# A change to a kernel

A Trainium2 kernel in raw Bass. Each change is traced through the code before it is run; then its result is given, and at the end why.

## The inputs

From the reference program:

~~~python
kernel_name = 'mk_flamingo_gated_d2_seqx_r8_1ddd31'
~~~

The reference program's inputs, by name, type and shape:

~~~text
x: float32 [8, 256, 256]
ctx_2048: float32 [8, 64, 256]
mask_1xSxS2_ff0: float32 [1, 256, 64]
g_xattn: float32 [2]
g_ffn: float32 [2]
L0_xattn_Wq: float32 [256, 2048]
L0_xattn_bq: float32 [2048]
L0_xattn_Wk: float32 [256, 512]
L0_xattn_bk: float32 [512]
L0_xattn_Wv: float32 [256, 512]
L0_xattn_bv: float32 [512]
L0_xattn_Wo: float32 [2048, 256]
L0_xattn_qn_w: float32 [128]
L0_xattn_kn_w: float32 [128]
L0_ffn_wq: float32 [256, 2048]
L0_ffn_bq: float32 [2048]
L0_ffn_wk: float32 [256, 2048]
L0_ffn_bk: float32 [2048]
L0_ffn_wv: float32 [256, 2048]
L0_ffn_bv: float32 [2048]
L0_ffn_wo: float32 [2048, 256]
L0_ffn_bo: float32 [256]
L0_ffn_ln1_w: float32 [256]
L0_ffn_ln1_b: float32 [256]
L0_ffn_ln2_w: float32 [256]
L0_ffn_ln2_b: float32 [256]
L0_ffn_w_gate: float32 [256, 4]
L0_ffn_we1: float32 [4, 256, 256]
L0_ffn_be1: float32 [4, 256]
L0_ffn_we2: float32 [4, 256, 256]
L0_ffn_be2: float32 [4, 256]
L1_xattn_wq: float32 [256, 2048]
L1_xattn_wk: float32 [256, 512]
L1_xattn_wv: float32 [256, 512]
L1_xattn_wo: float32 [2048, 256]
L1_xattn_wk_ctx: float32 [256, 512]
L1_xattn_wv_ctx: float32 [256, 512]
L1_xattn_q_norm_w: float32 [128]
L1_xattn_k_norm_w: float32 [128]
L1_ffn_gate_w: float32 [704, 256]
L1_ffn_up_w: float32 [704, 256]
L1_ffn_down_w: float32 [256, 704]
L1_ffn_gate_s: float32 [704]
L1_ffn_up_s: float32 [704]
L1_ffn_down_s: float32 [256]
~~~

## The kernel

This version passes the check below. Parts that the changes do not touch are left out, as marked.

~~~python
from collections import namedtuple
from contextlib import ExitStack
import numpy as np
import concourse.bass as bass
from concourse import mybir
F32 = mybir.dt.float32
F32R = mybir.dt.float32r
ALU = mybir.AluOpType
ACT = mybir.ActivationFunctionType
AX = mybir.AxisListType
P = 128
B, S, D = 8, 256, 256
SC = 64
T = S // P
KD = D // P
HD = 128
NH, NKV = 16, 4
G = 4
HG = NH // G
GW = HG * HD
E = 4
NI = G * B
FM = 6
FW = FM * P
# ... lines 25 to 30 stand in the diff
RowNorm = namedtuple("RowNorm", "stats inverse rows turn")
def ds(i, n=1):
    return bass.ds(i, n)
def pos(n):
    return max(n, 0) if isinstance(n, int) else n
# ... lines 36 to 42 left out
def build(nc, d, out, spill, stop=99):
    ctx = ExitStack()
    with ctx:
# ... lines 46 to 55 left out
        def sb(name, shape, dt=F32, where=ctx):
            return where.enter_context(nc.sbuf_tensor(name, shape, dt))
        pA = psum("pA", [P, 2, 512])
        pT = psum("pT", [P, 2, 512])
        pS = psum("pS", [P, 2, 512])
        pO = psum("pO", [P, 512])
        pF = psum("pF", [P, 512])
        R = sb("R", [P, B * T, D])
        XTh = sb("XTh", [P, KD, B * S], F32R)
        XTl = sb("XTl", [P, KD, B * S], F32R)
        Wh = [sb(f"Wh{k}", [P, n], F32R) for k, n in enumerate((8 * CW_F0, WSLOT))]
        Wl = [sb(f"Wl{k}", [P, n], F32R) for k, n in enumerate((8 * CW_F0, WSLOT))]
# ... lines 68 to 93 left out
        def split(pool, raw_in, split_hi, split_done, cw, step, s, slot):
# ... lines 95 to 100 left out
            pool.tensor_tensor(Wl[slot][:, ds(col, cw)], raw, hi.bitcast(F32),
                               ALU.subtract).then_inc(split_done, 1)
# ... lines 103 to 116 left out
        before = sb("before", [P, E, E])
        def row_norm(name, scope, xn=None, first=0, keep=0):
# ... lines 119 to 195 left out
        def first_high(e, b, xa):
            e.activation(XTh[:, :, columns(b)], xa, ACT.Copy).then_inc(n1["hi"], 1)
# ... lines 198 to 205 left out
        def low_w(pool, split_hi, split_done, cw, step, s, slot):
            at = ds((step % 8) * cw, cw)
            pool.wait_ge(split_hi, step + 1)
            pool.tensor_tensor(Wl[slot][:, at], RAW[:, s, 0:cw], Wh[slot][:, at].bitcast(F32),
                               ALU.subtract).then_inc(split_done, 1)
        def three(e, o, ah, al, bh, bl, first, last):
            e.matmul(o, ah, bh, start=first, stop=False)
            e.matmul(o, ah, bl, start=False, stop=False)
            return e.matmul(o, al, bh, start=False, stop=last)
# ... lines 215 to 217 left out
        def folded(e, q, step, s):
# ... lines 219 to 221 left out
            e.tensor_tensor(RAW[:, s, 0:n], RAW[:, s, 0:n], q0[:, s, 0:n], ALU.subtract).then_inc(q["fold"], 1)
# ... lines 223 to 226 left out
        def folded_high(e, q, step, s, slot):
# ... lines 228 to 232 left out
            e.activation(Wh[slot][:, ds(c * CW_X0, CW_X0)], RAW[:, s, 0:CW_X0], ACT.Copy).then_inc(q["hi"], 1)
# ... lines 234 to 244 left out
        def first_stage(name, q, norm, xn, cT, wkv, kb, ss, KTh, KTl, VT, Ah, Al, bk, bv, wcol, mask):
# ... lines 246 to 280 left out
            def pe(e):
# ... lines 282 to 299 left out
                def weights_of(h):
# ... lines 301 to 303 left out
                    key_weights(e, 0, h, KTh, KTl, pT[:, h % 2, :]).then_inc(q["ap"], 1)
                def norm_tr(b):
                    e.wait_ge(q["one"], 1)
# ... lines 307 to 329 left out
            def act(e):
                def squares(c):
# ... lines 332 to 345 left out
                def take_keys(c):
                    e.wait_ge(q["t"], c + 1)
                    e.activation(KTh[:, :, c * P:(c + 1) * P], pT[:, c % 2, :].rearrange("p (h n) -> p h n", h=NKV),
                                 ACT.Copy, scale=wcol[:, 2:3]).then_inc(q["te"], 1)
                def weights_high(h):
                    e.wait_ge(q["ap"], h + 1)
                    e.activation(of_head(Ah, h), by_batch(pT[:, h % 2, :]), ACT.Copy).then_inc(q["ah"], 1)
                def high(b):
                    e.wait_ge(q["tr"], b + 1)
                    e.activation(XTh[:, :, columns(b)], halves_of(bank(b)), ACT.Copy).then_inc(q["nhi"], 1)
# ... lines 356 to 387 left out
            def dve(e):
# ... lines 389 to 398 left out
                def low(b):
                    e.wait_ge(q["nhi"], b + 1)
                    e.tensor_tensor(XTl[:, :, columns(b)], halves_of(bank(b)), XTh[:, :, columns(b)].bitcast(F32),
                                    ALU.subtract).then_inc(q["nlo"], 1)
                def keys_low(c):
                    e.wait_ge(q["te"], c + 1)
# ... lines 405 to 408 left out
                def weights_low(h):
                    e.wait_ge(q["ah"], h + 1)
                    e.tensor_tensor(of_head(Al, h), by_batch(pT[:, h % 2, :]), of_head(Ah, h).bitcast(F32),
                                    ALU.subtract).then_inc(q["al"], 1)
# ... lines 413 to 437 left out
            def pool(e):
                def inverse(c):
                    e.wait_ge(q["sq"], c + 1)
                    e.tensor_scalar(ss[:, c, :], ss[:, c, :], 1.0 / HD, 1e-6, ALU.mult, ALU.add).then_inc(q["p"], 1)
# ... lines 442 to 449 left out
                e.memset(xn[:, :, :, 0:1], 1.0).then_inc(q["one"], 1)
# ... lines 451 to 513 left out
        def cross_attention_0():
# ... lines 515 to 545 left out
            PT = sb("x0_PT", [P, 2, 2, S], F32, x0)
            VSh = sb("x0_VSh", [P, P], F32R, x0)
            VSl = sb("x0_VSl", [P, P], F32R, x0)
# ... lines 549 to 579 left out
            def pool(e):
                def vs(i):
# ... lines 582 to 586 left out
                    e.tensor_tensor(VSl[:, :], src, VSh[:, :].bitcast(F32), ALU.subtract).then_inc(q["vs"], 1)
# ... lines 588 to 720 left out
            def act(e):
# ... lines 722 to 726 left out
                def squares(i, s, t):
# ... lines 728 to 849 left out
        def self_attention(name, scope, w_here, cw_here, w_next, cw_next):
            NQ, NT = 6, 4
            SW, OFF, WID, MASK = 3 * P, (0, P), (P, S), (slice(P, S), slice(0, S))
# ... lines 853 to 857 left out
            qT = sb(name + "_qT", [P, 2, HG, S], F32, scope)
            kT = sb(name + "_kT", [P, 2, HG, S], F32, scope)
            V = sb(name + "_V", [P, 2, T, GW], F32, scope)
# ... lines 861 to 864 left out
            PT = sb(name + "_PT", [P, 2, SW], F32, scope)
            OTh = sb(name + "_OTh", [P, 2, HG, S], F32R, scope)
            OTl = sb(name + "_OTl", [P, 2, HG, S], F32R, scope)
# ... lines 868 to 878 left out
            turns = []
# ... lines 880 to 884 left out
            place = {x: c for c, x in enumerate(turns)}
            def at_p(i, h):
                return place["p", i, h]
# ... lines 888 to 901 left out
            def pe(e):
# ... lines 903 to 924 left out
                def p_tr(i, h):
                    c = at_p(i, h)
                    e.wait_ge(q["pn"], HG * i + h + 1)
                    e.wait_ge(q["te"], pos(c - 1))
# ... lines 929 to 932 left out
                def attend(i, h):
                    e.wait_ge(q["te"], at_p(i, h) + 1)
                    e.wait_ge(q["ot"], HG * i + h)
                    if h == 0:
                        e.wait_ge(q["taken"], NQ * i + NQ)
                    v = slice(h * HD, (h + 1) * HD)
                    e.matmul(pO[:, 0:S], V[:, i % 2, 0, v], PT[:, h % 2, 0:S], start=True, stop=False)
                    e.matmul(pO[:, P:S], V[:, i % 2, 1, v], PT[:, h % 2, S:S + P], start=False, stop=True
                             ).then_inc(q["pv"], 1)
                def out_proj(i, t):
                    g = i // 8
                    e.wait_ge(q["ot"], HG * i + HG)
# ... lines 945 to 953 left out
                def first_tr(b):
                    c = place["first", b]
                    e.wait_ge(q["te"], c - 1)
                    first_turn(e, b, xn1, pT[:, c % 2, :]).then_inc(q["tr"], 1)
                def norm_tr(b):
                    c = place["norm", b]
                    e.wait_ge(q["te"], c - 1)
                    norm.turn(e, b, pT[:, c % 2, :]).then_inc(q["tr"], 1)
                def logits(b):
                    c = place["gate", b]
                    e.wait_ge(q["te"], c)
# ... lines 965 to 982 left out
                for i in range(NI):
                    j, k = i + 1, i + 2
                    one, two = j < NI, k < NI
# ... lines 986 to 1034 left out
            def act(e):
# ... lines 1036 to 1050 left out
                def p_ev(i, h):
                    c = at_p(i, h)
                    e.wait_ge(q["tr"], c + 1)
                    e.wait_ge(q["pv"], pos(HG * i + h - 1))
                    e.activation(PT[:, h % 2, :], pT[:, c % 2, 0:SW], ACT.Copy).then_inc(q["te"], 1)
                def exp(i, h):
                    e.wait_ge(q["sct"], HG * i + h + 1)
                    for t in range(T):
                        x = PB[:, h, OFF[t]:OFF[t] + WID[t]]
                        ins = e.activation(x, x, ACT.Exp, scale=-1.0, bias=nm[:, h, t:t + 1],
                                           accum_out=sm[:, h, t:t + 1])
# ... lines 1062 to 1068 left out
                def o_ev(i, h):
                    e.wait_ge(q["pv"], HG * i + h + 1)
                    e.wait_ge(q["f"], pos(i - 1))
                    e.activation(OTh[:, i % 2, h, :], pO[:, 0:S], ACT.Copy).then_inc(q["oth"], 1)
                def first_ev(b):
# ... lines 1074 to 1076 left out
                    first_affine(e, xa1, pT[:, c % 2, :]).then_inc(q["te"], 1)
# ... lines 1078 to 1085 left out
                def norm_ev(b):
# ... lines 1087 to 1092 left out
                    ins.then_inc(q["te"], 1)
                def norm_high(b):
                    e.wait_ge(q["te"], place["norm", b] + 1)
                    e.activation(XTh[:, :, columns(b)], xa[:, b % 2], ACT.Copy).then_inc(q["nhi"], 1)
                def logits_ev(b):
                    c = place["gate", b]
                    e.wait_ge(q["tr"], c + 1)
                    e.activation(lgs[:, T * b:T * b + T, :], pT[:, c % 2, 0:T * E].rearrange("p (t e) -> p t e", t=T),
                                 ACT.Copy).then_inc(q["te"], 1)
# ... lines 1102 to 1111 left out
                for i in range(NI):
                    j, k = i + 1, i + 2
                    one, two = j < NI, k < NI
# ... lines 1115 to 1128 left out
                    if 1 <= i <= 4:
                        e.wait_ge(q["te"], place["first", i + 3] + 1)
# ... lines 1131 to 1161 left out
            def dve(e):
                e.wait_ge(q["const"], 96)
                def take(i, n):
# ... lines 1165 to 1173 left out
                    else:
# ... lines 1175 to 1177 left out
                        e.wait_ge(q["pv"], pos(HG * (i - 1)))
                        e.tensor_tensor(V[:, i % 2, n - 4, :], pA[:, n % 2, :], bv[:, g % 2, :], ALU.add
                                        ).then_inc(q["taken"], 1)
                def soft(i, h):
                    e.wait_ge(q["sc"], HG * i + h + 1)
                    if i:
                        e.wait_ge(q["tr"], at_p(i - 1, h) + 1)
# ... lines 1185 to 1194 left out
                def o_low(i, h):
                    e.wait_ge(q["oth"], HG * i + h + 1)
                    e.tensor_tensor(OTl[:, i % 2, h, :], pO[:, 0:S], OTh[:, i % 2, h, :].bitcast(F32),
                                    ALU.subtract).then_inc(q["ot"], 1)
# ... lines 1199 to 1223 left out
                def norm_rows(b):
                    if b >= 2:
                        e.wait_ge(q["tr"], place["norm", b - 2] + 1)
# ... lines 1227 to 1229 left out
                def norm_low(b):
                    e.wait_ge(q["nhi"], b + 1)
                    e.tensor_tensor(XTl[:, :, columns(b)], xa[:, b % 2], XTh[:, :, columns(b)].bitcast(F32),
                                    ALU.subtract).then_inc(q["nlo"], 1)
# ... lines 1234 to 1242 left out
                for i in range(NI):
                    j, k = i + 1, i + 2
                    one, two = j < NI, k < NI
# ... lines 1246 to 1259 left out
                    if i < 4:
                        if i:
                            e.wait_ge(q["tr"], place["first", i + 3] + 1)
# ... lines 1263 to 1269 left out
                    o_low(i, 2)
                    if i:
                        add_out(i - 1)
                    if one:
# ... lines 1274 to 1285 left out
                    if one:
# ... lines 1287 to 1289 left out
                    o_low(i, 3)
# ... lines 1291 to 1299 left out
            def pool(e):
                e.wait_ge(q["const"], 96)
                def rotate(i, n):
                    m, g = NT * i + n, i // 8
                    y = sw[:, n, :, :]
                    x = (kT if n % 2 else qT)[:, i % 2, 2 * (n // 2):2 * (n // 2) + 2, :]
# ... lines 1306 to 1325 left out
        def feed_up(e, i, m):
            c = FM * i + m
            e.wait_ge(ff_up["h"], pos(c - 1))
            for j, at in ((0, 0), (1, KD * FW)):
                o = pA[:, m % 2, j * S:(j + 1) * S]
                for k in range(KD):
                    w = slice(at + k * FW + m * P, at + k * FW + (m + 1) * P)
                    xh, xl = XTh[:, k, i * S:(i + 1) * S], XTl[:, k, i * S:(i + 1) * S]
                    e.matmul(o, Wh[1][:, w], xh, start=(k == 0), stop=False)
# ... lines 1335 to 1341 stand in the diff
            NU, NT = 3, 3
            WKV = KD * GW
            t2 = sb("x1_t2", [P, T, GW], F32, scope)
# ... lines 1345 to 1360 stand in the diff
                j = [i + 1] * (i + 1 < NI)
                turns += [("p", i, 0), ("p", i, 1)] + [("q", x, n) for x in j for n in (0, 1)] + [("p", i, 2)]
                turns += [("q", x, 2) for x in j] + [("norm", i - 26)] * (i >= 26) + [("p", i, 3)]
            place = {x: c for c, x in enumerate(turns)}
            def at_qk(i, n):
# ... lines 1366 to 1371 stand in the diff
            def halves(x, swap=False):
                v = x.rearrange("p (a d) -> p a d", a=2)
                return v[:, ::-1, :] if swap else v
            def table(x, t):
                return bc(halves(x[:, t, :]), 1, HG)
            def proj_kv(e, i):
# ... lines 1378 to 1381 left out
                for t in range(T):
                    for k in range(KD):
                        cc = slice(WKV + k * 2 * HD, WKV + (k + 1) * 2 * HD)
                        ins = three(e, pA[:, NU * i % 2, t * 2 * HD:(t + 1) * 2 * HD], x_part(XTh, i, k, t),
                                    x_part(XTl, i, k, t), Wh[(g + 1) % 2][:, cc], Wl[(g + 1) % 2][:, cc],
                                    k == 0, k == KD - 1)
                ins.then_inc(q["proj"], 1)
            def proj_q(e, i, t):
# ... lines 1390 to 1394 left out
                else:
                    e.wait_ge(q["tk"], i + 1)
                for k in range(KD):
                    cc = slice(k * GW, (k + 1) * GW)
                    ins = three(e, pA[:, (NU * i + 1 + t) % 2, :], x_part(XTh, i, k, t), x_part(XTl, i, k, t),
                                Wh[(g + 1) % 2][:, cc], Wl[(g + 1) % 2][:, cc], k == 0, k == KD - 1)
# ... lines 1401 to 1407 stand in the diff
                                      ident[:, :])
# ... lines 1409 to 1426 stand in the diff
                for h in range(HG):
                    x = pA[:, (NU * i + 1 + t) % 2, h * HD:(h + 1) * HD]
                    ins = e.activation(x, x, ACT.Square, accum_out=ssq[:, t, h:h + 1])
                ins.then_inc(q["tq"], 1)
            def q_ev(e, i, t):
                c = at_qk(i, t)
                e.wait_ge(q["tr"], c + 1)
                e.wait_ge(q["sc"], HG * i)
                e.activation(qT[:, :, t * P:(t + 1) * P], pT[:, c % 2, :].rearrange("p (h n) -> p h n", h=HG),
                             ACT.Copy).then_inc(q["te"], 1)
            def k_ev(e, i):
                c = at_qk(i, 2)
                e.wait_ge(q["tr"], c + 1)
                e.wait_ge(q["sc"], pos(HG * (i - 1)))
                e.activation(kT[:, i % 2, SC:SC + S], pT[:, c % 2, 0:S], ACT.Copy).then_inc(q["te"], 1)
            def take_q(e, i, t):
# ... lines 1443 to 1447 left out
                if i:
                    e.wait_ge(q["tr"], at_qk(i - 1, t) + 1)
                e.tensor_tensor(heads(QR[:, t, :]), heads(b), table(cosT, t), ALU.mult).then_inc(q["rot"], 1)
            def rotate_k(e, i):
                e.wait_ge(q["rk"], i + 1)
                if i >= 2:
                    e.wait_ge(q["tr"], at_qk(i - 2, 2) + 1)
                x = pA[:, NU * i % 2, :].rearrange("p (t a n) -> p t a n", t=T, a=2)
                for t in range(T):
# ... lines 1457 to 1464 stand in the diff
                e.wait_ge(q["sc"], pos(HG * (i - 1)))
                e.tensor_copy(kT[:, i % 2, :].rearrange("p (a n) -> p a n", n=SC)[:, ::5, :],
                              bc(KT[:, g, b * SC:(b + 1) * SC], 1, 2))
            def inverse_norm_k(e, i):
                e.wait_ge(q["kv"], i + 1)
                e.tensor_scalar(ssk[:, :], ssk[:, :], 1.0 / HD, 1e-6, ALU.mult, ALU.add).then_inc(q["rka"], 1)
                e.wait_ge(q["rka"], i + 1)
                e.tensor_tensor(ssk[:, :], ssk[:, :], mhalf[:, 0:T], ALU.pow).then_inc(q["rk"], 1)
            def sum_k(e, i):
                e.wait_ge(q["tk"], i + 1)
                e.tensor_tensor(KR[:, i % 2, :, :], KR[:, i % 2, :, :], tk[:, i % 2, :, :], ALU.add
                                ).then_inc(q["rope"], 1)
            def sum_q(e, i, t):
                e.wait_ge(q["rot"], T * i + t + 1)
                e.tensor_tensor(QR[:, t, :], QR[:, t, :], t2[:, t, :], ALU.add).then_inc(q["rope"], 1)
            def inverse_norms_q(e, i):
                e.wait_ge(q["tq"], T * i + T)
                e.wait_ge(q["sct"], pos(HG * (i - 1)))
                a = nrq[:, i % 2].rearrange("p t h -> p (t h)")
                e.tensor_scalar(a, ssq[:, :, :].rearrange("p t h -> p (t h)"), HD * 1e-6, None, ALU.add
                                ).then_inc(q["rqa"], 1)
                e.wait_ge(q["rqa"], i + 1)
# ... lines 1487 to 1511 stand in the diff
            def sp(e):
                for i in range(NI):
# ... lines 1514 to 1521 left out
            def pe(e):
                def scores(i, h):
                    e.wait_ge(q["te"], at_qk(i, 2) + 1)
                    e.wait_ge(q["sct"], pos(HG * i + h - 1))
                    e.matmul(pS[:, h % 2, 0:SC + P], qT[:, h, 0:P], kT[:, i % 2, SC + P:2 * SC + S],
                             start=True, stop=True)
                    e.matmul(pS[:, h % 2, SC + P:2 * SC + P + S], qT[:, h, P:S], kT[:, i % 2, 0:SC + S],
                             start=True, stop=True).then_inc(q["sc"], 1)
# ... lines 1530 to 1567 stand in the diff
                    e.wait_ge(q["tk"], NI)
                    e.wait_ge(q["split"], NI - 2)
                    e.wait_ge(q["nlo"], 1)
                    feed_up(e, 0, m)
                scores(0, 0)
                proj_q(e, 1, 0)
                scores(0, 1)
                proj_q(e, 1, 1)
                for i in range(NI):
                    j, k = i + 1, i + 2
                    one, two = j < NI, k < NI
                    p_tr(i, 0)
                    scores(i, 2)
                    if two:
# ... lines 1582 to 1588 stand in the diff
                        q_tr(e, j, 0)
# ... lines 1590 to 1596 stand in the diff
                    else:
# ... lines 1598 to 1604 stand in the diff
                        proj_q(e, k, 0)
                    if i >= 26:
                        norm_tr(i - 26)
                    p_tr(i, 3)
                    if one:
# ... lines 1610 to 1616 stand in the diff
            def act(e):
# ... lines 1618 to 1625 stand in the diff
                        x = PB[:, h, OFF[t]:OFF[t] + WID[t]]
                        ins = e.activation(x, x, ACT.Exp, scale=-1.0, bias=nm[:, h, t:t + 1],
                                           accum_out=sm[:, h, t:t + 1])
                    ins.then_inc(q["ex"], 1)
                def normalise(i, h):
                    e.wait_ge(q["rs"], HG * i + h + 1)
                    for t in range(T):
# ... lines 1633 to 1642 stand in the diff
                    e.wait_ge(q["f"], pos(i - 1))
                    high_w(e, raw_in, q["hi"], cw_next if g == G - 1 else cw_here, i, i % 2, g % 2)
                def norm_ev(b):
                    c = place["norm", b]
                    e.wait_ge(q["tr"], c + 1)
                    e.wait_ge(q["nlo"], b)
                    e.activation(xa, pT[:, c % 2, :].rearrange("p (k n) -> p k n", k=KD), ACT.Copy
                                 ).then_inc(q["te"], 1)
                    e.wait_ge(q["te"], c + 1)
                    e.activation(XTh[:, :, columns(b)], xa, ACT.Copy).then_inc(q["nhi"], 1)
                exp(0, 0)
                squares(e, 1, 0)
                normalise(0, 0)
                exp(0, 1)
                squares(e, 1, 1)
                for i in range(NI):
                    j, k = i + 1, i + 2
                    one, two = j < NI, k < NI
                    p_ev(i, 0)
                    normalise(i, 1)
# ... lines 1663 to 1681 stand in the diff
                    if i >= 26:
                        norm_ev(i - 26)
                    p_ev(i, 3)
                    if one:
                        normalise(j, 0)
                    if two:
# ... lines 1688 to 1694 stand in the diff
                e.activation(unused[:, :], mhalf[:, 0:1], ACT.Silu)
                phase_end(e, name)
            def dve(e):
                def soft(i, h):
# ... lines 1699 to 1701 left out
                    if i:
                        e.wait_ge(q["tr"], at_p(i - 1, h) + 1)
                    for t in range(T):
                        x = slice(OFF[t], OFF[t] + WID[t])
                        ins = e.tensor_tensor_reduce(PB[:, h, x], pS[:, h % 2, x], mask[:, x],
                                                     nrq[:, i % 2, t, h:h + 1], 1e38, ALU.add, ALU.min,
                                                     nm[:, h, t:t + 1])
                    ins.then_inc(q["sct"], 1)
                def recip(i, h):
# ... lines 1711 to 1720 stand in the diff
                    r = R[:, T * (i % 8):T * (i % 8) + T, :]
                    e.scalar_tensor_tensor(r, pF[:, :].rearrange("p (t n) -> p t n", t=T), tanhg[:, 2:3], r,
                                           ALU.mult, ALU.add).then_inc(q["acc"], 1)
                def norm_rows(b):
                    if b >= 2:
                        e.wait_ge(q["tr"], place["norm", b - 2] + 1)
# ... lines 1727 to 1730 left out
                take_q(e, 1, 0)
                recip(0, 0)
                soft(0, 1)
                take_q(e, 1, 1)
                recip(0, 1)
                for i in range(NI):
                    j, k = i + 1, i + 2
# ... lines 1738 to 1766 stand in the diff
                add_out(NI - 1)
                phase_end(e, name)
            def pool(e):
                e.memset(half[:, :], 0.0).then_inc(q["vz"], 1)
                for t in range(T):
                    e.wait_ge(q["vz"], t + 1)
                    e.memset(half[t * SC:(t + 1) * SC, t:t + 1], 1.0).then_inc(q["vz"], 1)
# ... lines 1774 to 1784 stand in the diff
                def norm_low(b):
                    e.wait_ge(q["nhi"], b + 1)
                    e.tensor_tensor(XTl[:, :, columns(b)], xa, XTh[:, :, columns(b)].bitcast(F32),
                                    ALU.subtract).then_inc(q["nlo"], 1)
# ... lines 1789 to 1818 left out
        def experts(scope, head, KT, VC, kn, tables, mask):
            name = "moe"
            NM = D // P
            NB = B * T
            NU = B * E
            W2 = E * KD * D
            xsp = sb("moe_xs", [P, 2, T, D], F32, scope)
# ... lines 1826 to 1830 left out
            xn = sb("n3_xn", [P, 2, T, D], F32, scope)
# ... lines 1832 to 1841 left out
            b2 = sb("moe_b2", [P, E * D], F32, scope)
            cT = head.t2
            wk, wv = head.QR, head.qT[:, :, :].rearrange("p (k a) n -> p k (a n)", k=KD)
            kb = VC[:, 0:4, :]
            ss = sb("c1_ss", [P, 4, NKV], F32, scope)
            wrow = head.KR[:, :, :, :].rearrange("p u t n -> p (u t) n")
            unused = sb("moe_unused", [P, 1], F32, scope)
            cosT, sinT, cosk, sink = tables
# ... lines 1850 to 1876 left out
            def pe(e):
# ... lines 1878 to 1909 left out
                def norm_tr(b):
                    e.wait_ge(q["nlo"], b)
                    norm.turn(e, b, pF[:, :]).then_inc(q["ntr"], 1)
# ... lines 1913 to 1939 left out
            def act(e):
                def context_squares(x):
# ... lines 1942 to 1944 left out
                    for h in range(NKV):
                        ins = e.activation(wrow[:, h, :], kb[:, x, h * HD:(h + 1) * HD], ACT.Square,
                                           accum_out=ss[:, x, h:h + 1])
                    ins.then_inc(q["csq"], 1)
                def context_t_ev(x):
                    e.wait_ge(q["ct"], x + 1)
                    e.activation(KT[:, :, x * P:(x + 1) * P], pO[:, :].rearrange("p (h n) -> p h n", h=NKV),
                                 ACT.Copy, scale=kn[:, 0:1]).then_inc(q["cte"], 1)
# ... lines 1953 to 1959 left out
                def norm_high(b):
                    e.wait_ge(q["ntr"], b + 1)
                    e.activation(XTh[:, :, columns(b)], by_half(pF[:, :]), ACT.Copy).then_inc(q["nhi"], 1)
# ... lines 1963 to 1999 left out
            def dve(e):
# ... lines 2001 to 2036 left out
                def low(c):
                    e.wait_ge(q["hhi"], c + 1)
                    e.tensor_tensor(HMl[:, c % 4], bank(c).rearrange("p (m n) -> p m n", m=NM),
                                    HMh[:, c % 4].bitcast(F32), ALU.subtract).then_inc(q["hlo"], 1)
# ... lines 2041 to 2074 left out
                def norm_low(b):
                    e.wait_ge(q["nhi"], b + 1)
                    e.tensor_tensor(XTl[:, :, columns(b)], by_half(pF[:, :]), XTh[:, :, columns(b)].bitcast(F32),
                                    ALU.subtract).then_inc(q["nlo"], 1)
                def context_copy(x):
                    e.wait_ge(q["ck"], x + 1)
                    e.tensor_copy(kb[:, x, :], pO[:, :]).then_inc(q["ckb"], 1)
                def context_norm(x):
                    e.wait_ge(q["crk"], x + 1)
                    v = kb[:, x, :].rearrange("p (h d) -> p h d", h=NKV)
                    e.tensor_tensor(v, v, bc(ss[:, x, :], 2, HD), ALU.mult).then_inc(q["ckn"], 1)
# ... lines 2086 to 2116 left out
            def pool(e):
                def context_inverse(x):
                    e.wait_ge(q["csq"], x + 1)
                    e.tensor_scalar(ss[:, x, :], ss[:, x, :], 1.0 / HD, 1e-6, ALU.mult, ALU.add).then_inc(q["cp"], 1)
# ... lines 2121 to 2163 left out
        def feed_forward(scope):
# ... lines 2165 to 2183 left out
            def pe(e):
                def norm_tr(b):
                    norm.turn(e, b, pT[:, b % 2, :]).then_inc(q["tr"], 1)
# ... lines 2187 to 2224 left out
            def dve(e):
# ... lines 2226 to 2229 left out
                def low(b):
                    e.wait_ge(q["nhi"], b - 5)
                    e.tensor_tensor(XTl[:, :, columns(b)], pT[:, b % 2, :].rearrange("p (k n) -> p k n", k=KD),
                                    XTh[:, :, columns(b)].bitcast(F32), ALU.subtract).then_inc(q["nlo"], 1)
# ... lines 2234 to 2259 left out
            def pool(e):
# ... lines 2261 to 2264 left out
                def body(i, s, _):
                    for m in range(FM):
# ... lines 2267 to 2271 left out
                        e.tensor_tensor(HDl[:, s, m, :], HDf[:, m % 2, :], HDh[:, s, m, :].bitcast(F32),
                                        ALU.subtract).then_inc(q["hl"], 1)
# ... lines 2274 to 2443 left out
~~~

## The check

Each version is built for the chip and then run in the instruction-level simulator with its race detector on. The run must end, and the outputs must be finite and agree with the reference within bounds. A version can fail by a data race, a semaphore race, a deadlock, NaN or inf, wrong values, a read of memory that it has not written, or a refusal by the build. The simulator fills memory that was never written with NaN and refuses most reads of bytes that still belong to an earlier tile.

## Change 1, to the kernel above

~~~diff
--- before.py
+++ after.py
@@ -25,6 +25,7 @@
 WSLOT = 2 * KD * FW + FM * D
 CW_X0, CW_F0, CW_MOE, CW_X1, CW_FF = 384, 512, 512, 320, WSLOT // 8
 HB = B // 2
+PR = HG // 2
 NEG = -1e30
 H2 = HD // 2
 Phase = namedtuple("Phase", "sync gpsimd scalar vector tensor")
@@ -1335,7 +1336,7 @@
                     e.matmul(o, Wh[1][:, w], xl, start=False, stop=False)
                     ins = e.matmul(o, Wl[1][:, w], xh, start=False, stop=(k == KD - 1))
             ins.then_inc(ff_up["gu"], 1)
-        Head = namedtuple("Head", "q QR qT kT V KR nrq at_p at_qk place proj_kv proj_q q_tr k_tr take_kv squares q_ev k_ev "
+        Head = namedtuple("Head", "q QR qT kT Vh Vl KR nrq at_p at_qk bank_free place proj_kv proj_q q_tr k_tr take_kv squares q_ev k_ev "
                           "take_q rotate_k context_keys inverse_norm_k sum_k sum_q inverse_norms_q t2")
         def cross_head(scope, KT, tables):
             cosT, sinT, cosk, sink = tables
@@ -1345,16 +1346,16 @@
             QR = sb("x1_QR", [P, T, GW], F32, scope)
             KR = sb("x1_KR", [P, 2, T, HD], F32, scope)
             tk = sb("x1_tk", [P, 2, T, HD], F32, scope)
-            sk = sb("x1_sk", [P, T, HD], F32, scope)
             ssq = sb("x1_ssq", [P, T, HG], F32, scope)
             nrq = sb("x1_nrq", [P, 2, T, HG], F32, scope)
             ssk = sb("x1_ssk", [P, T], F32, scope)
             qT = sb("x1_qT", [P, HG, S], F32, scope)
             kT = sb("x1_kT", [P, 2, 2 * SC + S], F32, scope)
-            V = sb("x1_V", [P, 3, T, HD], F32, scope)
+            Vh = sb("x1_Vh", [P, 3, T, HD], F32R, scope)
+            Vl = sb("x1_Vl", [P, 3, T, HD], F32R, scope)
             names = ("nhi", "nlo", "raw0", "raw1", "hi", "split", "proj", "kv", "tk", "tq", "rot", "rka", "rk", "rope", "rqa",
                      "rqb", "rq", "tr", "te", "sc", "sct", "ex", "rs", "pn", "pv", "oth", "ot", "f", "acc",
-                     "vz", "vs")
+                     "vz", "vs", "vsf", "vsh", "pl")
             q = {x: lasting_sem("x1_" + x) for x in names}
             turns = [("q", 0, 0), ("q", 0, 1), ("q", 0, 2)]
             for i in range(NI):
@@ -1366,6 +1367,10 @@
                 return place["q", i, n]
             def at_p(i, h):
                 return place["p", i, h]
+            def bank_free(e, c):
+                e.wait_ge(q["te"], pos(c - 1))
+                if c >= 2 and turns[c - 2][0] == "p":
+                    e.wait_ge(q["pl"], HG * turns[c - 2][1] + turns[c - 2][2] + 1)
             def heads(x, swap=False):
                 v = x.rearrange("p (h a d) -> p h a d", a=2, d=H2)
                 return v[:, :, ::-1, :] if swap else v
@@ -1401,7 +1406,7 @@
                 ins.then_inc(q["proj"], 1)
             def q_tr(e, i, t):
                 c = at_qk(i, t)
-                e.wait_ge(q["te"], pos(c - 1))
+                bank_free(e, c)
                 e.wait_ge(q["rope"], NT * i + 2 + t)
                 for h in range(HG):
                     ins = e.transpose(pT[:, c % 2, h * P:(h + 1) * P], QR[:, t, h * HD:(h + 1) * HD],
@@ -1409,18 +1414,18 @@
                 ins.then_inc(q["tr"], 1)
             def k_tr(e, i):
                 c = at_qk(i, 2)
-                e.wait_ge(q["te"], pos(c - 1))
+                bank_free(e, c)
                 e.wait_ge(q["rope"], NT * i + 1)
                 for t in range(T):
                     ins = e.transpose(pT[:, c % 2, (1 - t) * P:(2 - t) * P], KR[:, i % 2, t, :], ident[:, :])
                 ins.then_inc(q["tr"], 1)
             def take_kv(e, i):
                 e.wait_ge(q["proj"], NU * i + 1)
-                e.wait_ge(q["pv"], pos(HG * (i - 2)))
+                e.wait_ge(q["pv"], pos(PR * (i - 2)))
                 x = pA[:, NU * i % 2, :].rearrange("p (t a n) -> p t a n", t=T, a=2)
                 for t in range(T):
-                    e.activation(sk[:, t, :], x[:, t, 0, :], ACT.Square, accum_out=ssk[:, t:t + 1])
-                e.activation(V[:, i % 3, :, :], x[:, :, 1, :], ACT.Copy).then_inc(q["kv"], 1)
+                    e.activation(tk[:, i % 2, t, :], x[:, t, 0, :], ACT.Square, accum_out=ssk[:, t:t + 1])
+                e.activation(Vh[:, i % 3, :, :], x[:, :, 1, :], ACT.Copy).then_inc(q["kv"], 1)
             def squares(e, i, t):
                 e.wait_ge(q["rot"], T * i + t + 1)
                 e.wait_ge(q["rqa"], i)
@@ -1457,8 +1462,9 @@
                     r = ssk[:, t:t + 1]
                     e.scalar_tensor_tensor(halves(KR[:, i % 2, t, :]), halves(x[:, t, 0, :]), r,
                                            halves(cosk[:, t, :]), ALU.mult, ALU.mult)
-                    ins = e.scalar_tensor_tensor(halves(tk[:, i % 2, t, :]), halves(x[:, t, 0, :], True), r,
-                                                 halves(sink[:, t, :]), ALU.mult, ALU.mult)
+                    e.scalar_tensor_tensor(halves(tk[:, i % 2, t, :]), halves(x[:, t, 0, :], True), r,
+                                           halves(sink[:, t, :]), ALU.mult, ALU.mult)
+                ins = e.tensor_tensor(Vl[:, i % 3, :, :], x[:, :, 1, :], Vh[:, i % 3, :, :].bitcast(F32), ALU.subtract)
                 ins.then_inc(q["tk"], 1)
             def context_keys(e, i):
                 g, b = i // 8, i % 8
@@ -1487,25 +1493,28 @@
                 e.tensor_tensor(a, a, mhalf[:, :], ALU.pow).then_inc(q["rqb"], 1)
                 e.wait_ge(q["rqb"], i + 1)
                 e.tensor_scalar(a, a, -1.0, None, ALU.mult).then_inc(q["rq"], 1)
-            return Head(q, QR, qT, kT, V, KR, nrq, at_p, at_qk, place, proj_kv, proj_q, q_tr, k_tr, take_kv, squares, q_ev,
+            return Head(q, QR, qT, kT, Vh, Vl, KR, nrq, at_p, at_qk, bank_free, place, proj_kv, proj_q, q_tr, k_tr, take_kv, squares, q_ev,
                         k_ev, take_q, rotate_k, context_keys, inverse_norm_k, sum_k, sum_q, inverse_norms_q, t2)
         def cross_attention_1(scope, head, KT, VC, mask, w_here, cw_here, w_next, cw_next):
             name = "x1"
-            (q, QR, qT, kT, V, KR, nrq, at_p, at_qk, place, proj_kv, proj_q, q_tr, k_tr, take_kv, squares, q_ev, k_ev, take_q,
+            (q, QR, qT, kT, Vh, Vl, KR, nrq, at_p, at_qk, bank_free, place, proj_kv, proj_q, q_tr, k_tr, take_kv, squares, q_ev, k_ev, take_q,
              rotate_k, context_keys, inverse_norm_k, sum_k, sum_q, inverse_norms_q, t2) = head
             NU, NT = 3, 3
+            AT = 8 * CW_X1
             OFF, WID = (0, SC + P), (SC + P, SC + S)
             WO = KD * (GW + 2 * HD)
-            VS = sb(name + "_VS", [P, 2, T, HD], F32, scope)
+            VS = sb(name + "_VS", [P, T, HD], F32, scope)
+            PTh, PTl = (x[0][:, AT:AT + 2 * 4 * P].rearrange("p (a n) -> p a n", a=2) for x in (Wh, Wl))
+            VSh, VSl = (x[0][:, AT + 8 * P:AT + 8 * P + 2 * T * HD].rearrange("p (s t n) -> p s t n", s=2, t=T)
+                        for x in (Wh, Wl))
             half = sb(name + "_half", [P, T], F32, scope)
             unused = sb(name + "_unused", [P, 1], F32, scope)
             PB = sb(name + "_P", [P, HG, 4 * P], F32, scope)
             nm = sb(name + "_nm", [P, HG, T], F32, scope)
             sm = sb(name + "_sm", [P, HG, T], F32, scope)
             rs = sb(name + "_rs", [P, HG, T], F32, scope)
-            PT = sb(name + "_PT", [P, 2, 4 * P], F32, scope)
-            OTh = sb(name + "_OTh", [P, 2, HG, S], F32R, scope)
-            OTl = sb(name + "_OTl", [P, 2, HG, S], F32R, scope)
+            OTh = sb(name + "_OTh", [P, 3, 2, S], F32R, scope)
+            OTl = sb(name + "_OTl", [P, 3, 2, S], F32R, scope)
             xa = KT[:, 2, :].rearrange("p (k n) -> p k n", k=KD)
             norm = row_norm("n4", scope, KT[:, 0:2, :].rearrange("p u (t n) -> p u t n", t=T))
             raw_in = [q["raw0"], q["raw1"]]
@@ -1530,38 +1539,43 @@
                 def p_tr(i, h):
                     c = at_p(i, h)
                     e.wait_ge(q["pn"], HG * i + h + 1)
-                    e.wait_ge(q["te"], pos(c - 1))
+                    bank_free(e, c)
                     for j, b in enumerate((1, 0, 3, 2)):
                         ins = e.transpose(pT[:, c % 2, j * P:(j + 1) * P], PB[:, h, b * P:(b + 1) * P],
                                           ident[:, :])
                     ins.then_inc(q["tr"], 1)
-                def attend(i, h):
-                    e.wait_ge(q["te"], at_p(i, h) + 1)
-                    e.wait_ge(q["ot"], HG * i + h)
-                    if h == 0:
-                        e.wait_ge(q["kv"], i + 1)
+                def attend(i, hp):
+                    m = PR * i + hp
+                    e.wait_ge(q["pl"], HG * i + 2 * hp + 2)
+                    e.wait_ge(q["ot"], m)
+                    if hp == 0:
+                        e.wait_ge(q["tk"], i + 1)
                         e.wait_ge(q["vs"], i + 1)
-                    e.matmul(pO[:, 0:S], V[:, i % 3, 0, :], PT[:, h % 2, P:P + S], start=True, stop=False)
-                    e.matmul(pO[:, P:S], V[:, i % 3, 1, :], PT[:, h % 2, P + S:2 * P + S], start=False, stop=False)
+                    o = pO[:, :].rearrange("p (a n) -> p a n", a=2)
+                    s, v = i % 2, i % 3
+                    three(e, o, Vh[:, v, 0, :], Vl[:, v, 0, :], PTh[:, :, P:P + S], PTl[:, :, P:P + S], True, False)
+                    three(e, o[:, :, P:S], Vh[:, v, 1, :], Vl[:, v, 1, :], PTh[:, :, P + S:2 * P + S],
+                          PTl[:, :, P + S:2 * P + S], False, False)
                     for t in range(T):
-                        ins = e.matmul(pO[:, t * P:(t + 1) * P], VS[:, i % 2, t, :], PT[:, h % 2, 0:P],
-                                       start=False, stop=(t == 1))
+                        ins = three(e, o[:, :, t * P:(t + 1) * P], VSh[:, s, t, :], VSl[:, s, t, :], PTh[:, :, 0:P],
+                                    PTl[:, :, 0:P], False, t == 1)
                     ins.then_inc(q["pv"], 1)
                 def out_proj(i, t):
                     g = i // 8
-                    e.wait_ge(q["ot"], HG * i + HG)
+                    e.wait_ge(q["ot"], PR * i + PR)
                     e.wait_ge(q["split"], 8 * g)
                     e.wait_ge(q["acc"], i)
                     r = slice(t * P, (t + 1) * P)
                     for h in range(HG):
                         cc = slice(WO + h * D, WO + (h + 1) * D)
-                        ins = three(e, pF[:, t * D:(t + 1) * D], OTh[:, i % 2, h, r], OTl[:, i % 2, h, r],
+                        m = (PR * i + h // 2) % 3
+                        ins = three(e, pF[:, t * D:(t + 1) * D], OTh[:, m, h % 2, r], OTl[:, m, h % 2, r],
                                     Wh[(g + 1) % 2][:, cc], Wl[(g + 1) % 2][:, cc], h == 0, h == HG - 1)
                     if t == T - 1:
                         ins.then_inc(q["f"], 1)
                 def norm_tr(b):
                     c = place["norm", b]
-                    e.wait_ge(q["te"], c - 1)
+                    bank_free(e, c)
                     norm.turn(e, b, pT[:, c % 2, :]).then_inc(q["tr"], 1)
                 def next_up(e, m):
                     e.wait_ge(q["tq"], T * NI)
@@ -1582,7 +1596,6 @@
                         proj_kv(e, k)
                     if not one:
                         next_up(e, 0)
-                    attend(i, 0)
                     p_tr(i, 1)
                     scores(i, 3)
                     if one:
@@ -1590,7 +1603,7 @@
                         q_tr(e, j, 1)
                     if i:
                         out_proj(i - 1, 0)
-                    attend(i, 1)
+                    attend(i, 0)
                     p_tr(i, 2)
                     if one:
                         k_tr(e, j)
@@ -1598,7 +1611,6 @@
                         next_up(e, 1)
                     if i:
                         out_proj(i - 1, 1)
-                    attend(i, 2)
                     if one:
                         scores(j, 0)
                     if two:
@@ -1610,7 +1622,7 @@
                         scores(j, 1)
                     if two:
                         proj_q(e, k, 1)
-                    attend(i, 3)
+                    attend(i, 1)
                 out_proj(NI - 1, 0)
                 out_proj(NI - 1, 1)
                 phase_end(e, name)
@@ -1618,8 +1630,8 @@
                 def p_ev(i, h):
                     c = at_p(i, h)
                     e.wait_ge(q["tr"], c + 1)
-                    e.wait_ge(q["pv"], pos(HG * i + h - 1))
-                    e.activation(PT[:, h % 2, :], pT[:, c % 2, :], ACT.Copy).then_inc(q["te"], 1)
+                    e.wait_ge(q["pv"], PR * i + h // 2)
+                    e.activation(PTh[:, h % 2, :], pT[:, c % 2, :], ACT.Copy).then_inc(q["te"], 1)
                 def exp(i, h):
                     e.wait_ge(q["sct"], HG * i + h + 1)
                     for t in range(T):
@@ -1633,10 +1645,12 @@
                         x = PB[:, h, OFF[t]:OFF[t] + WID[t]]
                         ins = e.activation(x, x, ACT.Copy, scale=rs[:, h, t:t + 1])
                     ins.then_inc(q["pn"], 1)
-                def o_ev(i, h):
-                    e.wait_ge(q["pv"], HG * i + h + 1)
-                    e.wait_ge(q["f"], pos(i - 1))
-                    e.activation(OTh[:, i % 2, h, :], pO[:, 0:S], ACT.Copy).then_inc(q["oth"], 1)
+                def o_ev(i, hp):
+                    m = PR * i + hp
+                    e.wait_ge(q["pv"], m + 1)
+                    e.wait_ge(q["f"], pos(i - 1 + hp))
+                    e.activation(OTh[:, m % 3], pO[:, :].rearrange("p (a n) -> p a n", a=2), ACT.Copy
+                                 ).then_inc(q["oth"], 1)
                 def w_high(i):
                     g = i // 8
                     e.wait_ge(q["proj"], NU * 8 * g)
@@ -1663,19 +1677,17 @@
                     exp(i, 2)
                     if two:
                         take_kv(e, k)
-                    o_ev(i, 0)
                     p_ev(i, 1)
                     normalise(i, 2)
                     if one:
                         q_ev(e, j, 0)
                         q_ev(e, j, 1)
                     exp(i, 3)
-                    o_ev(i, 1)
+                    o_ev(i, 0)
                     p_ev(i, 2)
                     if one:
                         k_ev(e, j)
                     normalise(i, 3)
-                    o_ev(i, 2)
                     w_high(i)
                     if one:
                         exp(j, 0)
@@ -1688,7 +1700,7 @@
                         squares(e, k, 0)
                     if one:
                         exp(j, 1)
-                    o_ev(i, 3)
+                    o_ev(i, 1)
                     if two:
                         squares(e, k, 1)
                 e.wait_ge(ff_up["scales"], 32)
@@ -1711,10 +1723,16 @@
                     e.wait_ge(q["ex"], HG * i + h + 1)
                     e.wait_ge(q["pn"], pos(HG * (i - 1) + h + 1))
                     e.reciprocal(rs[:, h, :], sm[:, h, :]).then_inc(q["rs"], 1)
-                def o_low(i, h):
-                    e.wait_ge(q["oth"], HG * i + h + 1)
-                    e.tensor_tensor(OTl[:, i % 2, h, :], pO[:, 0:S], OTh[:, i % 2, h, :].bitcast(F32),
-                                    ALU.subtract).then_inc(q["ot"], 1)
+                def p_low(i, h):
+                    c = at_p(i, h)
+                    e.wait_ge(q["te"], c + 1)
+                    e.tensor_tensor(PTl[:, h % 2, :], pT[:, c % 2, :], PTh[:, h % 2, :].bitcast(F32), ALU.subtract
+                                    ).then_inc(q["pl"], 1)
+                def o_low(i, hp):
+                    m = PR * i + hp
+                    e.wait_ge(q["oth"], m + 1)
+                    e.tensor_tensor(OTl[:, m % 3], pO[:, :].rearrange("p (a n) -> p a n", a=2),
+                                    OTh[:, m % 3].bitcast(F32), ALU.subtract).then_inc(q["ot"], 1)
                 def add_out(i):
                     e.wait_ge(q["f"], i + 1)
                     e.wait_ge(q["acc"], i)
@@ -1738,29 +1756,32 @@
                     one, two = j < NI, k < NI
                     soft(i, 2)
                     recip(i, 2)
-                    o_low(i, 0)
+                    p_low(i, 0)
                     soft(i, 3)
                     if two:
                         rotate_k(e, k)
                     recip(i, 3)
+                    p_low(i, 1)
                     if i >= 26:
                         norm_rows(i - 26)
-                    o_low(i, 1)
+                    o_low(i, 0)
+                    p_low(i, 2)
                     if i:
                         add_out(i - 1)
-                    o_low(i, 2)
                     if one:
                         soft(j, 0)
                     if two:
                         take_q(e, k, 0)
                     if one:
                         recip(j, 0)
+                    p_low(i, 3)
+                    if one:
                         soft(j, 1)
                     if two:
                         take_q(e, k, 1)
                     if one:
                         recip(j, 1)
-                    o_low(i, 3)
+                    o_low(i, 1)
                     if 25 <= i < NI - 1:
                         e.wait_ge(q["acc"], i)
                         norm.stats(e, i - 25)
@@ -1774,11 +1795,17 @@
                 e.wait_ge(q["vz"], T + 1)
                 def context_values(i):
                     g = i // 8
-                    e.wait_ge(q["pv"], pos(HG * (i - 1)))
+                    e.wait_ge(q["pv"], pos(PR * (i - 1)))
+                    e.wait_ge(q["vs"], i)
                     for t in range(T):
-                        ins = e.tensor_scalar(VS[:, i % 2, t, :], VC[:, i % 8, g * HD:(g + 1) * HD],
+                        ins = e.tensor_scalar(VS[:, t, :], VC[:, i % 8, g * HD:(g + 1) * HD],
                                               half[:, t:t + 1], None, ALU.mult)
-                    ins.then_inc(q["vs"], 1)
+                    ins.then_inc(q["vsf"], 1)
+                    e.wait_ge(q["vsf"], i + 1)
+                    e.tensor_copy(VSh[:, i % 2], VS[:, :, :]).then_inc(q["vsh"], 1)
+                    e.wait_ge(q["vsh"], i + 1)
+                    e.tensor_tensor(VSl[:, i % 2], VS[:, :, :], VSh[:, i % 2].bitcast(F32), ALU.subtract
+                                    ).then_inc(q["vs"], 1)
                 def w_low(i):
                     g = i // 8
                     low_w(e, q["hi"], q["split"], cw_next if g == G - 1 else cw_here, i, i % 2, g % 2)
~~~

### Trace

1. The hunks in order.
 - Constant `PR = HG // 2` = 2.
 - `Head` gains `Vh`, `Vl`, `bank_free` and loses `V`.
 - `cross_head`: `sk` is dropped, V is split into two F32R tensors, and semaphores `vsf`, `vsh`, `pl` are added.
 - `bank_free` is added: a `te` wait plus a `pl` wait for a pT bank.
 - `q_tr`, `k_tr`, `p_tr` and `norm_tr` use `bank_free`.
 - `take_kv`: squares go to `tk`, values go to `Vh`, and the `pv` count is rescaled.
 - `rotate_k`: also writes `Vl`.
 - Buffers: PTh/PTl and VSh/VSl are carved from `Wh[0]`/`Wl[0]`, VS shrinks to one slot, and OTh/OTl become three slots of head pairs.
 - `attend` runs on head pairs, filling the pO bank. `out_proj`, `p_ev`, `o_ev` and `o_low` follow, and `p_low` is new.
 - The PE, ACT and DVE loop bodies are reordered.
 - `context_values` splits VS into high and low on Pool.

2. Names and shapes. The fields of `Head`, the order of the `return Head(...)` and the unpacking agree: `KR, nrq, at_p, at_qk, bank_free, place`. `pO[:, :]` is [128, 512], seen as 2 × 256, which is one 2 KiB bank. The moving operand `PTh[:, :, P:P + S]` is 2 × 256 = 512 columns, at the limit of one matmul. That closes.

3. Does the carve-out fit and stay clear of weights? `AT` = 8 × 320 = 2560, PTh ends at 3584, and VSh takes 2·2·128 = 512 up to 4096. `Wh[0]` has 8 × 512 = 4096 columns. The x1 weights end at WO + 4·256 = 1536 + 1024 = 2560. The `cw_next` chunks are written when g = 3, in slot 1. Within the phase nothing overlaps; the boundary with the expert phase lies in lines left out.

4. Does the junk write into `tk` race with `sum_k(i - 2)`? `k_tr(i-2)` waits for `rope`, and PE issues it in trip i-3, before `proj_kv(i)` in trip i-2. `take_kv(i)` waits for `proj` ≥ 3i+1. The read by `sum_k` is therefore ordered before the write. `rotate_k(i)` writes `tk` after `rk`, which follows `kv`. Closed.

5. Vh/Vl slots: i%3 was last read by `attend(i-3)`, and `pv` ≥ 2(i-2) covers both pairs of i-3. `Vl` is written after `rk`, hence after `kv`. `attend` waits for `tk` ≥ i+1, whose increment now sits on the Vl instruction. Closed.

6. OT slots: m = 2i reuses the slot of pair 2(i-2)+1, and `f` ≥ i-1 covers it. m = 2i+1 reuses the slot of pair 2(i-1), and `f` ≥ i covers it. PE issues `out_proj(i-1, 1)` before `attend(i, 1)`, so that wait can be met.

7. PT: `p_ev(i, 2)` waits for `pv` ≥ 2i+1, so `attend(i, 0)` has read the pair. `p_low` follows `te` ≥ c+1, hence `p_ev`. Pool's chain `vsf` → `vsh` → `vs`, with the wait `vs` ≥ i at the head, orders VS, VSh and VSl, and `pv` ≥ 2(i-1) frees the slot.

8. pT banks: turns start q(0,0), q(0,1), q(0,2) at 0 to 2. Trip 0 then adds p(0,0) = 3, p(0,1) = 4, q(1,0) = 5, q(1,1) = 6, p(0,2) = 7, q(1,2) = 8, p(0,3) = 9. `bank_free` looks at `turns[c - 2]`.
 - c = 5 needs `pl` ≥ 1, from `p_low(0, 0)`.
 - c = 6 looks at turn 4, p(0,1), and needs `pl` ≥ 2, from `p_low(0, 1)`.
 - c = 9 looks at turn 7, p(0,2), and needs `pl` ≥ 3.
 Every reader of the bank is covered, so no bank is overwritten early. The question that remains is whether DVE reaches each `p_low` in time.

9. Can `p_low(0, 1)` be issued before `q_tr(1, 1)` is needed? DVE in trip 0 issues `soft(0,2)`, `recip(0,2)`, `p_low(0,0)`, `soft(0,3)`, `rotate_k(2)`, `recip(0,3)`, and only then `p_low(0,1)`. `recip` begins with `e.wait_ge(q["ex"], HG * i + h + 1)`, so `recip(0,3)` needs `ex` ≥ 4.

10. Who brings `ex` to 4? Each `exp` increments once, after its inner loop. `exp(0,0)` and `exp(0,1)` give 2 before the loop, and `exp(0,2)` in trip 0 gives 3. The fourth is `exp(0,3)`. ACT's printed order there is `p_ev(i, 1)`, `normalise(i, 2)`, `q_ev(e, j, 0)`, `q_ev(e, j, 1)`, `exp(i, 3)`. So `exp(0,3)` stands behind `q_ev(1,1)` on ACT, whose queue the Trainium skill gives as strict FIFO.

11. `q_ev(1, 1)` has c = 6 and waits for `tr` ≥ 7. Each turn adds one to `tr` and PE issues the turns in list order, so the seventh increment is `q_tr(1,1)`; later transposes stand behind it in PE's program. `q_tr(1,1)` first runs `bank_free(e, 6)`, which needs `pl` ≥ 2.

12. The circle is whole: PE at `q_tr(1,1)` waits for `p_low(0,1)` on DVE. DVE is held at `recip(0,3)` by `ex` ≥ 4. ACT would raise `ex` in `exp(0,3)` but is held at `q_ev(1,1)` for PE's transpose. Could anything else raise `pl` or `ex`? `pl` is incremented only in `p_low`, and `p_low(0,0)` gives 1; `ex` is incremented only in `exp`.

13. Does an earlier stop hide it? `p_tr(0,1)`, c = 4, looks at turn 2, a "q", and waits only for `te`. `soft(0,3)` needs `scores(0,3)`, which PE issues before `q_tr(1,0)`. `rotate_k(2)` needs `take_kv(2)`, which ACT issues before `p_ev(0,1)`. If any of these stalled, the run would still stop. In the former order DVE's eviction did not gate the pT bank, because `q_tr` waited for `te` alone, which ACT raises in `p_ev(0,1)`.

14. Weighing: the buffer moves, counts and slots close. The cycle of steps 9 to 12 holds in the first trip and on every schedule, since each link is program order on one engine or a semaphore with a single source. The forecast is a hang in trip 0 of the second cross-attention, with PE, ACT and DVE each waiting for the next.

Verdict before the run: it deadlocks (chance of passing: 3 in 100).

### Result

The version deadlocked.

~~~text
DeadlockException: Deadlock detected!
simulate(): machine quiescent with 8 timeline(s) still parked — deadlock:
  Core 0: DVE waits for ACT, ACT waits for PE, PE waits for DVE.
  Core 0: DVE is stuck at I-13326 (EventSemaphore, just before kernel.py:1725): x1_ex (Sem248) is 3 and must be >= 4. ACT I-7147 (Activation, kernel.py:1639) would add 1, but comes 3 instructions after I-7143, where ACT is stuck; 124 more instructions would add to it.
  Core 0: ACT is stuck at I-7143 (EventSemaphore, just before kernel.py:1440): x1_tr (Sem244) is 6 and must be >= 7. PE I-23568 (Matmult, kernel.py:1412) would add 1, but comes 4 instructions after I-23564, where PE is stuck; 223 more instructions would add to it.
  Core 0: PE is stuck at I-23564 (EventSemaphore, just before kernel.py:1412): x1_pl (Sem161) is 1 and must be >= 2. DVE I-13329 (TensorTensor, kernel.py:1729) would add 1, but comes 2 instructions after I-13326, where DVE is stuck; 126 more instructions would add to it.
  Core 0: PL is stuck at I-2349 (TensorTensor, kernel.py:210): x1_hi (Sem231) is 0 and must be >= 1. ACT I-7163 (Activation, kernel.py:205) would add 1, but comes 13 instructions after I-7143, where ACT is stuck; 31 more instructions would add to it.
  Core 0: SP is stuck at I-323 (DMACopy, kernel.py:93): x1_split (Sem232) is 0 and must be >= 1. PL I-2349 (TensorTensor, kernel.py:210) would add 1, but PL is stuck at it; 31 more instructions would add to it.
~~~

## Trying a fix

Steps 9 to 12 found it: `x1_pl` 1 of 2 holds PE, `x1_tr` 6 of 7 ACT, `x1_ex` 3 of 4 DVE. The repair puts `p_low(i, 1)` before `recip(i, 3)`; that reciprocal is needed only by `normalise(i, 3)`, behind both `q_ev` calls.

~~~diff
--- before.py
+++ after.py
@@ -1761,6 +1761,6 @@
                     if two:
                         rotate_k(e, k)
+                    p_low(i, 1)
                     recip(i, 3)
-                    p_low(i, 1)
                     if i >= 26:
                         norm_rows(i - 26)
~~~

`p_low(i, 1)` now needs only `p_ev(i, 1)`, which ACT issues before both `q_ev` calls; then `q_tr(j, 1)`, `exp(i, 3)` and `recip(i, 3)` follow. Counts and slots stay as they are. The later `p_low(i, 2)` and `p_low(i, 3)` stand before no wait that they need in return, also in trips with a `norm` turn. The remaining risk is a race or tolerance fault after trip 0, notably where `Wh[0]` meets the left-out expert phase. Chance of passing: 83 in 100.

The patched version passed the check.

The pass confirms that the swap breaks the cycle and that the check found no second fault behind it; the patched version was not run on a chip. It cures the fault and gives up only a little freedom: `recip(i, 3)` now stands behind `p_low(i, 1)`. Moving `exp(i, 3)` ahead of both `q_ev` calls on ACT would also break this cycle.

Forecast: "now needs only `p_ev(i, 1)`" holds for its own wait; `soft(i, 3)` and `rotate_k(e, k)` still stand ahead of it on DVE. "stand before no wait that they need in return" should read "stand behind no wait that needs them in return".

## Why change 1 failed

The rule comes from the code: each engine runs its own program in order, and each of the three waits in the cycle is raised by only one engine. A release must therefore not stand behind a wait that needs the bank's next use. Before the change ACT's eviction alone released a pT bank, and ACT issued it ahead of both `q_ev` calls.

A chip would hang too: the cycle consists of semaphore waits in the programs, and the Trainium skill on hangs lists an unsatisfiable set of semaphore waits as a cause. Not run on a chip.

The trace in hindsight. The forecast was right. Steps 9 to 12 decided it, and they hold. Step 8's numbering recounts: three initial turns, then p(0,1) at 4 and q(1,1) at 6.

Step 13 holds for the bank waits: the earlier `te` wait of `q_tr(1, 1)` was for 5, raised by `p_ev(0, 1)`. Its "only" and "alone" are too strong, since `p_tr` also waits for `pn` and `q_tr` for `rope`; the forecast does not rest on that.

Step 3 left the boundary with the expert phase open, and step 4 leaned on Pool's order, which is left out. The deadlocked run settles neither; the pass of the patched version shows only that the checker raised no fault there.

To carry over. When a bank's release gains a second reader on another engine, follow the new wait through each engine's program order. Check that the releasing instruction does not stand behind a wait whose increment needs that same bank's next use.
